# A change to a kernel

A Trainium2 kernel in raw Bass. Each change is traced through the code before it is run; then its result is given, and at the end why.

## The inputs

From the reference program:

~~~python
kernel_name = 'mk_gnn_ffn_d1_gnn_r8_54e299'
~~~

The reference program's inputs, by name, type and shape:

~~~text
x: float32 [1250, 1024]
src: int32 [40000]
dst: int32 [40000]
L0_gnn_rms_w: float32 [1024]
L0_gnn_W_down: float32 [1024, 256]
L0_gnn_Wl: float32 [256, 256]
L0_gnn_Wr: float32 [256, 256]
L0_gnn_att: float32 [4, 64]
L0_gnn_W_up: float32 [256, 1024]
L0_ffn_Wq: float32 [512, 1024]
L0_ffn_keys: float32 [4, 128, 2, 64]
L0_ffn_down_embed: float32 [2048, 1024]
L0_ffn_up_embed: float32 [2048, 1024]
L0_ffn_Wg: float32 [512, 1024]
L0_ffn_Wu: float32 [512, 1024]
L0_ffn_Wd: float32 [1024, 512]
~~~

## The kernel

This version passes the check below. Parts that the changes do not touch are left out, as marked.

~~~python
from contextlib import ExitStack
import concourse.bass as bass
from concourse import mybir
F32 = mybir.dt.float32
BF16 = mybir.dt.bfloat16
I32 = mybir.dt.int32
U32 = mybir.dt.uint32
ALU = mybir.AluOpType
ACT = mybir.ActivationFunctionType
AX = mybir.AxisListType
P = 128
BIG = 3.0e38
def gnn_then_peer_ffn(nc, x, src, dst, rms_w, w_down, w_l, w_r, att, w_up, wq_t, keys_t, down_t, up, wg_t, wu_t,
                      wd_t, out):
    N, D = x.shape
    HID = w_down.shape[1]
    HEADS, HD = att.shape
    NT = -(-N // P)
    LAST = N - (NT - 1) * P
    KD = D // P
    KH = HID // P
    T = 8
    HT = T // 2
    CH = T * P
    NCH = src.shape[0] // CH
    MAXV = NT * NCH + 2
    ROW = HID + HEADS
    SLOT = HD + 1
    NG = NT // 2
    GT = 2 * P
    QH = wq_t.shape[1] // (2 * HEADS)
    NK = keys_t.shape[3]
    TOP = 8
    INTER = wg_t.shape[1]
    KI = INTER // P
    NE = up.shape[0]
    NX = NE // NK
    QE = 4
    EB = NE // P // QE
    KEYP = 2 * HEADS
    assert KD * P == D and NG * 2 == NT and HEADS * HD == HID and NK == P and QH * 2 == P
    with ExitStack() as ctx:
        def sb(name, shape, dt=F32):
            return ctx.enter_context(nc.sbuf_tensor(name, shape, dt))
        def sem(name):
            return ctx.enter_context(nc.semaphore(name))
        xs = sb("xs", [P, NT, D])
        acc_all = sb("acc_all", [P, NT + 1, HEADS, SLOT])
        wup_s = sb("wup_s", [P, KH, D])
        ident = sb("ident", [P, P])
        ident_b = sb("ident_b", [P, P], BF16)
        iota_row = sb("iota_row", [P, P])
        iota_part = sb("iota_part", [P, 1])
        win_base = sb("win_base", [P, NT + 1])
        win_node = sb("win_node", [P, NT + 1])
        stats = sb("stats", [P, NT, 2, 6])
        meanvar = sb("meanvar", [P, NT, 2])
        nrm = sb("nrm", [P, 4, NT])
        pace_act = sb("pace_act", [P, 1])
        pace_dve = sb("pace_dve", [P, 1])
        pace_pool = sb("pace_pool", [P, 2], I32)
        zero_pool = sb("zero_pool", [P, 1], I32)
        WS = KD * INTER
        slot = [sb("slot0", [P, WS]), sb("slot1", [P, WS])]
        keys_s = sb("keys_s", [P, HEADS, 2, NK])
        wq_s = slot[0][:].rearrange("p (k n) -> p k n", k=KD)
        wg_s = slot[1][:].rearrange("p (k n) -> p k n", k=KD)
        AR = 27 * 1024
        arena = sb("arena", [P, AR])
        at = [0]
        def carve(n, dt=F32):
            w = n if dt != BF16 else n // 2
            v = arena[:, at[0]:at[0] + w]
            at[0] += w
            assert at[0] <= AR, at[0]
            return v if dt == F32 else v.bitcast(dt)
        xr3 = carve((NT + 1) * 3 * HID, BF16).rearrange("p (t s n) -> p t s n", t=NT + 1, s=3)
        att_b = carve(KH * HEADS).rearrange("p (k h) -> p k h", k=KH)
        dcol = carve(NCH * T)
        m_all = carve((NT + 1) * HEADS).rearrange("p (t h) -> p t h", t=NT + 1)
        visits = carve(2 * MAXV, I32).rearrange("p (a v) -> p a v", a=2)
        n_pairs = carve(2, I32)
        g_at = at[0]
        xla = carve(NT * ROW).rearrange("p (t n) -> p t n", t=NT)
        xl, al = xla[:, :, 0:HID], xla[:, :, HID:ROW]
        xr = carve(NT * HID).rearrange("p (t n) -> p t n", t=NT)
        s_at = at[0]
        wdn_s = carve(KD * HID).rearrange("p (k n) -> p k n", k=KD)
        wlr_s = carve(KH * 2 * HID).rearrange("p (k n) -> p k n", k=KH)
        zt = carve(KH * GT).rearrange("p (k c) -> p k c", k=KH)
        assert at[0] - s_at >= NT * HID
        s_res = arena[:, s_at:s_at + NT * HID].rearrange("p (t n) -> p t n", t=NT)
        rms_s = carve(KD)
        att_s = carve(HID)
        att2_s = carve(HID)
        dst_i = carve(NCH * T, I32)
        m_self = carve(NT * HEADS, BF16)
        e_self = carve(NT * HEADS)
# ... lines 99 to 102 left out
        visits_n = carve(MAXV)
        chunk_up = carve(NCH * T)
        chunk_dn = carve(NCH * T)
        assert WS >= 4 * D
        xn = slot[1][:, 0:2 * D].rearrange("p (i d) -> p i d", i=2)
        xnt = slot[1][:, 2 * D:4 * D].rearrange("p (k c) -> p k c", k=KD)
        visits_f = slot[1][:, 0:3 * MAXV].rearrange("p (a v) -> p a v", a=3)
        tmp320 = slot[1][:, 3 * MAXV:3 * MAXV + 2 * NCH * T].rearrange("p (a n) -> p a n", a=2)
        at[0] = g_at
        gath = carve(T * ROW).rearrange("p (t n) -> p t n", t=T)
        msg = [carve(T * HID).rearrange("p (t n) -> p t n", t=T) for _ in range(2)]
        wgt = carve(T * HEADS * SLOT).rearrange("p (t n) -> p t n", t=T)
        relu_t = carve(T * HID).rearrange("p (b n) -> p b n", b=2)
        oh_e = carve(T * P).rearrange("p (t n) -> p t n", t=T)
        oh_d = [carve(CH, BF16) for _ in range(2)]
        mask = carve(CH, BF16)
        drow = carve(CH, I32)
        idx = carve(T, I32)
        score_r = carve(2 * HEADS * HT * P, BF16).rearrange("p (b n) -> p b n", b=2)
        fold = carve(HEADS * HT * P, BF16).rearrange("p (h n) -> p h n", h=HEADS)
        dcol_c = [carve(T) for _ in range(2)]
        al_c = carve(T * HEADS)
        e_e = [carve(T * HEADS) for _ in range(2)]
        e_b = carve(T * HEADS, BF16)
        z_e = carve(T * HEADS)
        cmax = carve(HEADS)
        m_w = carve(HEADS, BF16)
# ... lines 130 to 138 left out
        f_at = at[0]
        o_s = carve(2 * HID).rearrange("p (i n) -> p i n", i=2)
        o_t = carve(KH * GT).rearrange("p (k c) -> p k c", k=KH)
        rden = carve(2 * HEADS).rearrange("p (i h) -> p i h", i=2)
# ... lines 143 to 148 left out
        COMP = 2 * HEADS * NK + 2 * HEADS * NX + 1
# ... lines 150 to 171 left out
        def parts(c):
            a, b = HEADS * NK, HEADS * NX
            return (c[:, 0:a].rearrange("p (h n) -> p h n", h=HEADS),
                    c[:, a:2 * a].rearrange("p (h n) -> p h n", h=HEADS),
                    c[:, 2 * a:2 * a + b].rearrange("p (h n) -> p h n", h=HEADS),
                    c[:, 2 * a + b:2 * a + 2 * b].rearrange("p (h n) -> p h n", h=HEADS),
                    c[:, COMP - 1:COMP])
        ps = ctx.enter_context(nc.psum_tensor("ps", [P, 8, 512], F32))
        def banks(a, n=1):
            return ps[:, a:a + n, :].rearrange("p b n -> p (b n)")
        xl_dram = nc.dram_tensor("xl_rows", (NT * P, ROW), F32, kind="Internal").ap()
        comp_dram = nc.dram_tensor("comp_rows", (NT, P, COMP), F32, kind="Internal").ap()
# ... lines 184 to 199 left out
        attb_zero = sem("attb_zero")
        attb_in = sem("attb_in")
        xl_out = sem("xl_out")
        bnd_ready = sem("bnd_ready")
        bnd_ps = sem("bnd_ps")
        sz_ready = sem("sz_ready")
        sp_ready = sem("sp_ready")
        tab_ready = sem("tab_ready")
        drow_in = sem("drow_in")
        idx_in = sem("idx_in")
        drow_free = sem("drow_free")
        idx_free = sem("idx_free")
        idx_seen = sem("idx_seen")
        g_in = [sem("g_in_a"), sem("g_in_b")]
        g_free = [sem("g_free_a"), sem("g_free_b")]
        ohd_ready = sem("ohd_ready")
        mask_ready = sem("mask_ready")
        mw_ready = sem("mw_ready")
        xre_ps = [sem("xre_ps_a"), sem("xre_ps_b")]
        msg_ready = [sem("msg_ready_a"), sem("msg_ready_b")]
        turn_ps = [sem("turn_ps_a"), sem("turn_ps_b")]
        relu_ready = [sem("relu_ready_a"), sem("relu_ready_b")]
        e_ps = sem("e_ps")
# ... lines 223 to 225 left out
        bc_copied = sem("bc_copied")
        fold_done = sem("fold_done")
        m_ready = sem("m_ready")
        me_ps = sem("me_ps")
# ... lines 230 to 273 left out
        yx_added = sem("yx_added")
        out_done = sem("out_done")
        block = ctx.enter_context(nc.Block())
        def phase(eng, n):
            eng.drain()
            eng.sem_inc(phase_done, 1)
            eng.wait_ge(phase_done, 5 * n)
        def run_visits(eng, front, both, last):
            later = eng.value_load(n_pairs[0:1, 1:2], min_val=NT // 2 - 1, max_val=MAXV // 2 - 2)
            front(0, 0)
            with eng.Fori(0, later) as i:
                both(1, 2 * i + 1, 2 * i)
                both(0, 2 * i + 2, 2 * i + 1)
            both(1, 2 * later + 1, 2 * later)
            last(2 * later + 1)
        def window_of(eng, v):
            return eng.value_load(visits[0:1, 0, bass.ds(v, 1)], min_val=0, max_val=NT)
        def chunk_of(eng, v):
            return eng.value_load(visits[0:1, 1, bass.ds(v, 1)], min_val=0, max_val=NCH - 1)
        @block.sync
        def _(sp):
            sp.dma_start(xs[:, 0:NT - 1, :], x[0:(NT - 1) * P, :].rearrange("(t p) d -> p t d", p=P)).then_inc(x_in, 16)
            sp.wait_ge(x_pad0, 1)
            sp.dma_start(xs[0:LAST, NT - 1, :], x[(NT - 1) * P:N, :]).then_inc(x_tail, 16)
            sp.dma_start(wdn_s, w_down.rearrange("(k p) n -> p k n", p=P)).then_inc(gw_in, 16)
            sp.dma_start(rms_s, rms_w).then_inc(gw_in, 16)
            sp.dma_start(wlr_s[:, :, 0:HID], w_l.rearrange("(k p) n -> p k n", p=P)).then_inc(gw_in, 16)
            sp.dma_start(wlr_s[:, :, HID:2 * HID], w_r.rearrange("(k p) n -> p k n", p=P)).then_inc(gw_in, 16)
            sp.dma_start(att_s, att.rearrange("(o h) d -> o (h d)", o=1).broadcast_to((P, HID))).then_inc(ew_in, 16)
            sp.dma_start(dst_i.rearrange("p (c t) -> p c t", t=T), dst.rearrange("(c p t) -> p c t", p=P, t=T)).then_inc(ew_in, 16)
            sp.wait_ge(attb_zero, 1)
# ... lines 305 to 310 left out
            sp.wait_ge(keys_zero, 1)
            for r in range(2):
                for a in range(2):
                    sp.dma_start(keys_s[QH * r:QH * r + QH, 2 * a:2 * a + 2, r, :],
                                 keys_t[:, a, r::2, :]).then_inc(fw_in, 16)
            sp.wait_ge(al_ready, 1)
            sp.dma_start(xl_dram.rearrange("(t p) n -> p t n", p=P), xla).then_inc(xl_out, 16)
            phase(sp, 1)
            sp.dma_start(wg_s, wg_t.rearrange("(k p) n -> p k n", p=P)).then_inc(fw_in, 16)
            def sp_front(par, v, before=None):
                c = chunk_of(sp, v)
                sp.wait_ge(idx_seen, v + 1)
                sp.wait_ge(idx_free, v + 1)
                sp.dma_start(idx, src[bass.ds(c * CH, CH)].rearrange("(p t) -> p t", t=T)).then_inc(idx_in, 16)
                sp.wait_ge(drow_free, v + 1)
                sp.dma_start(drow, dst[bass.ds(c * CH, CH)].rearrange("(o n) -> o n", o=1).broadcast_to((P, CH)))\
                    .then_inc(drow_in, 16)
            run_visits(sp, sp_front, sp_front, lambda v: None)
            phase(sp, 2)
            sp.dma_start(wu_s, wu_t.rearrange("(k p) n -> p k n", p=P)).then_inc(fw2_in, 16)
            sp.dma_start(wd_s, wd_t.rearrange("(k p) n -> p k n", p=P)).then_inc(fw2_in, 16)
            sp.wait_ge(fw2_in, 32)
            phase(sp, 3)
            with sp.Fori(0, NT) as t:
                sp.wait_ge(comp_ready, t + 1)
                sp.dma_start(comp_dram[bass.ds(t, 1), :, :].rearrange("o p n -> p (o n)"), comp).then_inc(comp_out, 16)
            sp.wait_ge(comp_out, 16 * NT + 16)
            phase(sp, 4)
            for q in range(QE):
                with sp.Fori(0, NG) as g:
                    for i in range(2):
                        sp.wait_ge(cmp_free, 2 * NG * q + 2 * g + i + 1)
                        sp.dma_start(cmp_in[:, i, :], comp_dram[bass.ds(2 * g + i, 1), :, :].rearrange("o p n -> p (o n)"))\
                            .then_inc(cmp_in_s[i], 16)
            sp.wait_ge(yx_added, NG * QE)
# ... lines 346 to 349 left out
        def _(pool):
            pool.memset(xs[:, NT - 1, :], 0.0).then_inc(x_pad0, 1)
            pool.memset(keys_s[:], 0.0).then_inc(keys_zero, 1)
            pool.memset(zero_pool[:], 0)
            pool.memset(att_b, 0.0).then_inc(attb_zero, 1)
            pool.memset(ident[:], 0.0).then_inc(const_ready, 1)
            pool.memset(ident_b[:], 0.0).then_inc(const_ready, 1)
            pool.wait_ge(const_ready, 2)
            for m in (ident, ident_b):
                pool.affine_select(out=m[:], in_=m[:], compare_op=ALU.not_equal, fill=1.0, base=0,
                                   pattern=[[-1, P]], channel_multiplier=1).then_inc(const_ready, 1)
            kw = dict(allow_small_or_imprecise_dtypes=True)
            pool.iota(iota_row[:], [[1, P]], base=0, channel_multiplier=0, **kw).then_inc(const_ready, 1)
            pool.iota(iota_part[:], [[0, 1]], base=0, channel_multiplier=1, **kw).then_inc(const_ready, 1)
            pool.iota(win_base[:], [[P, NT + 1]], base=0, channel_multiplier=0, **kw).then_inc(const_ready, 1)
            pool.iota(chunk_up.rearrange("p (c t) -> p c t", t=T), [[1, NCH], [0, T]], base=1, channel_multiplier=0, **kw)\
                .then_inc(const_ready, 1)
            pool.iota(chunk_dn.rearrange("p (c t) -> p c t", t=T), [[-1, NCH], [0, T]], base=NCH, channel_multiplier=0, **kw)\
                .then_inc(const_ready, 1)
            pool.iota(win_node[:], [[P, NT + 1]], base=0, channel_multiplier=1, **kw).then_inc(const_ready, 1)
            pool.iota(visits_n, [[1, MAXV]], base=0, channel_multiplier=0, **kw).then_inc(const_ready, 1)
            pool.wait_ge(const_ready, 11)
            pool.wait_ge(xl_out, 16)
            pool.sem_inc(idx_seen, 1)
            phase(pool, 1)
            def pool_front(par, v, before=None):
                for b in range(2):
                    if b == 0:
                        pool.wait_ge(idx_in, 16 * v + 16)
                    pool.wait_ge(g_free[b], v + 1)
                    pace = pool.tensor_tensor(pace_pool[:, b:b + 1], zero_pool[:], zero_pool[:], ALU.add)
                    if b == 1:
                        pace.then_inc(idx_seen, 1)
                    for t in range(b * HT, b * HT + HT):
                        pool.indirect_dma_start(gath[:, t, :], None, xl_dram[:, :],
                                                bass.IndirectOffsetOnAxis(ap=idx[:, t:t + 1], axis=0)).then_inc(g_in[b], 16)
            run_visits(pool, pool_front, pool_front, lambda v: None)
            for n in (2, 3, 4):
                phase(pool, n)
            def experts(q):
                b = q % 2
                pool.dma_start(slot[2 * b][:, :].rearrange("p (k n) -> p k n", k=KD),
                             down_t[:, q * EB * P:(q + 1) * EB * P].rearrange("(k p) n -> p k n", p=P)).then_inc(dw_in[b], 16)
                pool.dma_start(slot[2 * b + 1][:, :].rearrange("p (k n) -> p k n", k=EB),
                             up[q * EB * P:(q + 1) * EB * P, :].rearrange("(k p) n -> p k n", p=P)).then_inc(dw_in[b], 16)
            for q in range(QE):
                if q >= 2:
                    pool.wait_ge(yx_ps, NG * (q - 1))
                experts(q)
        @block.scalar
        def _(act):
            act.sem_inc(xnt_ready, 1)
            act.wait_ge(var_ready, 1)
            act.activation(nrm[:, 1, :], nrm[:, 0, :], ACT.Sqrt).then_inc(sd_ready, 1)
            act.wait_ge(var_ready, 2)
            act.activation(nrm[:, 3, :], nrm[:, 2, :], ACT.Sqrt).then_inc(sd_ready, 1)
            with act.Fori(0, NG) as g:
                act.wait_ge(xnt_ps, g + 1)
                act.activation(xnt.rearrange("p k c -> p (k c)"), banks(0, 4), ACT.Copy).then_inc(xnt_ready, 1)
            act.wait_ge(sz_ready, 1)
            act.activation(p_self, p_self, ACT.Exp).then_inc(sp_ready, 1)
            act.wait_ge(tab_ready, 1)
            phase(act, 1)
            for s in (*relu_ready, bc_copied, bc_copied):
                act.sem_inc(s, 1)
            def act_front(par, v):
                for b in range(2):
                    act.wait_ge(turn_ps[b], v + 1)
                    act.activation(relu_t[:, b, :], banks(2 * b, 2), ACT.Relu).then_inc(relu_ready[b], 1)
                act.wait_ge(e_ready, v + 1)
                act.activation(e_b, e_e[par], ACT.Copy).then_inc(eb_ready, 1)
                act.wait_ge(fold_done, v + 1)
                for k in range(2 * HEADS):
                    act.wait_ge(bc_ps, 8 * v + k + 1)
                    act.activation(score_r[:, k // HEADS, (k % HEADS) * HT * P:(k % HEADS + 1) * HT * P], banks(4 + k % 2), ACT.Copy)\
                        .then_inc(bc_copied, 1)
            def act_back(v):
                act.wait_ge(m_ready, v + 1)
                act.activation(m_s, m_d, ACT.Exp).then_inc(ms_ready, 1)
                act.wait_ge(z_ready, v + 1)
                act.activation(wgt.rearrange("p t (h s) -> p (t h) s", s=SLOT)[:, :, HD], z_e, ACT.Exp).then_inc(p_ready, 1)
            def act_both(par, v, before):
                act_back(before)
                act_front(par, v)
            run_visits(act, act_front, act_both, act_back)
            phase(act, 2)
            with act.Fori(0, NG) as g:
                act.wait_ge(ot_ps, g + 1)
                act.activation(o_t.rearrange("p k c -> p (k c)"), banks(0), ACT.Copy).then_inc(ot_ready, 1)
            act.wait_ge(var2_ready, 1)
            act.activation(nrm[:, 1, :], nrm[:, 0, :], ACT.Sqrt).then_inc(sd2_ready, 1)
            with act.Fori(0, NG) as g:
                act.wait_ge(ht_ps, g + 1)
                act.activation(pace_act[:], iota_part[:], ACT.Copy)
                act.activation(ht[:, :, bass.ds(g * GT, GT)], banks(0, 4).rearrange("p (k c) -> p k c", k=KD), ACT.Copy)
                act.drain()
                act.sem_inc(ht_ready, 1)
            phase(act, 3)
            act.sem_inc(qt_ready, 1)
            act.sem_inc(sim_ready, 2)
            with act.Fori(0, NG) as g:
                act.wait_ge(q_ps, g + 1)
# ... lines 452 to 466 left out
            phase(act, 4)
            act.sem_inc(st_ready, 1)
            act.sem_inc(sd_act, 1)
            for q in range(QE):
                with act.Fori(0, NG) as g:
# ... lines 472 to 476 left out
        def _(dve):
            dve.wait_ge(x_in, 16)
            dve.wait_ge(x_tail, 16)
            def all_stats():
                with dve.Fori(0, NT) as t:
                    for a in range(2):
                        dve.bn_stats(stats[:, bass.ds(t, 1), a, :].rearrange("p o s -> p (o s)"),
                                     xs[:, bass.ds(t, 1), a * 512:a * 512 + 512].rearrange("p o d -> p (o d)"))
                dve.drain()
                for t in range(NT):
                    dve.bn_aggr(meanvar[:, t, :], stats[:, t, :, :].rearrange("p a s -> p (a s)"))
                dve.drain()
            all_stats()
            dve.tensor_scalar(nrm[:, 0, :], meanvar[:, :, 1], 1e-5, None, ALU.add).then_inc(var_ready, 1)
            dve.wait_ge(sd_ready, 1)
            dve.reciprocal(nrm[:, 1, :], nrm[:, 1, :])
# ... lines 493 to 496 left out
            dve.drain()
            dve.tensor_scalar(nrm[:, 2, :], nrm[:, 2, :], 1e-6, None, ALU.add).then_inc(var_ready, 1)
            dve.wait_ge(gw_in, 64)
            for k in range(KD):
# ... lines 501 to 531 left out
            dve.drain()
            dve.tensor_scalar(al, e_self.rearrange("p (t h) -> p t h", t=NT), 0.2, None, ALU.mult).then_inc(al_ready, 1)
            for t in range(NT):
                dve.scalar_tensor_tensor(s_res[:, t, :].rearrange("p (h d) -> p h d", h=HEADS), acc_all[:, t, :, 0:HD], 0.0,
# ... lines 536 to 577 left out
            dve.wait_ge(bnd_ps, 1)
            dve.tensor_reduce(bnd_t[0:2 * NT, 0:1], ps[0:2 * NT, 7, 0:P], AX.X, ALU.max).then_inc(bnd_ready, 1)
            dve.wait_ge(bnd_ps, 2)
            r0 = bnd_r[0:1, :, :]
            dve.tensor_scalar(r0[:, 1, :], ps[0:1, 7, P:P + NT], 1.0, None, ALU.max)
            dve.tensor_scalar(r0[:, 0, :], ps[0:1, 7, P + NT:P + 2 * NT], -1.0, float(NCH), ALU.mult, ALU.add)
            dve.drain()
            dve.tensor_scalar(r0[:, 2, :], r0[:, 1, :], -1.0, None, ALU.add)
            dve.drain()
            dve.tensor_tensor(r0[:, 0, :], r0[:, 0, :], r0[:, 2, :], ALU.min)
# ... lines 588 to 610 left out
            dve.tensor_tensor(vf[:, 1, :], vf[:, 1, :], vf[:, 2, :], ALU.mult)
            dve.tensor_scalar(vf[:, 0, :], vf[:, 0, :], float(-NT), None, ALU.add)
            dve.drain()
            dve.tensor_tensor(vf[:, 0, :], vf[:, 0, :], vf[:, 2, :], ALU.mult)
            dve.tensor_scalar(r0[:, 4, 1:2], r0[:, 4, 0:1], 0.5, None, ALU.mult)
            dve.drain()
            dve.tensor_scalar(vf[:, 0, :], vf[:, 0, :], float(NT), None, ALU.add)
            dve.tensor_scalar(vf[:, 2, :], vn, 1.0, r0[:, 4, 1:2], ALU.add, ALU.is_le)
            dve.drain()
            dve.tensor_reduce(r0[:, 4, 2:3], vf[:, 2, :], AX.X, ALU.add)
            dve.tensor_copy(visits[0:1, :, :], vf[:, 0:2, :])
            dve.drain()
            dve.tensor_scalar(n_pairs[0:1, 1:2], r0[:, 4, 2:3], -1.0, None, ALU.add)
            dve.drain()
            dve.tensor_copy(n_pairs[0:1, 0:1], r0[:, 4, 2:3]).then_inc(tab_ready, 1)
            for s in (drow_free, idx_free, *g_free, fold_done):
                dve.sem_inc(s, 1)
            phase(dve, 1)
            def dve_one_hots(par, v):
                w, c = window_of(dve, v), chunk_of(dve, v)
                dve.wait_ge(drow_in, 16 * v + 16)
                dve.tensor_scalar(oh_d[par], drow, win_node[:, bass.ds(w, 1)], None, ALU.is_equal).then_inc(ohd_ready, 1)
                dve.tensor_scalar(dcol_c[par], dcol[:, bass.ds(c * T, T)], win_base[:, bass.ds(w, 1)], None, ALU.subtract)
                dve.drain()
                dve.sem_inc(drow_free, 1)
                dve.tensor_scalar(mask, oh_d[par], -1.0, BIG, ALU.add, ALU.mult).then_inc(mask_ready, 1)
            def dve_message(par, v, b):
                h = slice(b * HT, (b + 1) * HT)
                r = slice(b * HT * HEADS, (b + 1) * HT * HEADS)
                dve.wait_ge(g_in[b], 16 * HT * v + 16 * HT)
                dve.wait_ge(xre_ps[b], v + 1)
                dve.tensor_tensor(msg[par][:, h, :], gath[:, h, 0:HID], ps[:, 2 * b:2 * b + 2, :].rearrange("p b (t n) -> p (b t) n", t=2),
                                  ALU.add).then_inc(msg_ready[b], 1)
                dve.tensor_copy(al_c[:, r].rearrange("p (t h) -> p t h", t=HT), gath[:, h, HID:ROW])
                dve.drain()
                dve.sem_inc(g_free[b], 1)
                if b == 1:
                    dve.sem_inc(idx_free, 1)
            def dve_scores(par, v):
                dve.wait_ge(e_ps, v + 1)
                dve.tensor_tensor(e_e[par], al_c, ps[:, 6, 0:T * HEADS], ALU.add).then_inc(e_ready, 1)
            def dve_maxima(v):
                w = window_of(dve, v)
                m_wv = m_all[:, bass.ds(w, 1), :].rearrange("p o h -> p (o h)")
                n = HT * P
                dve.wait_ge(bc_copied, 8 * v + 10)
                dve.tensor_tensor(fold.rearrange("p h n -> p (h n)"), score_r[:, 0, :], score_r[:, 1, :], ALU.max)
                dve.drain()
                dve.sem_inc(fold_done, 1)
                for q in (2, 4):
                    dve.tensor_tensor(fold[:, :, 0:n // q], fold[:, :, 0:n // q], fold[:, :, n // q:2 * n // q], ALU.max)
                    dve.drain()
                dve.tensor_reduce(cmax, fold[:, :, 0:n // 4], AX.X, ALU.max)
                dve.drain()
                dve.tensor_tensor(m_n, cmax, m_wv, ALU.max)
                dve.drain()
                dve.tensor_copy(m_w, m_n).then_inc(mw_ready, 1)
                dve.tensor_tensor(m_d, m_wv, m_n, ALU.subtract).then_inc(m_ready, 1)
                dve.drain()
                dve.tensor_copy(m_wv, m_n)
            def dve_exponents(par, v):
                dve.wait_ge(me_ps, v + 1)
                dve.tensor_tensor(z_e, e_e[par], ps[:, 6, 64:64 + T * HEADS], ALU.subtract)
                dve.drain()
                dve.tensor_scalar(z_e, z_e, 80.0, None, ALU.min).then_inc(z_ready, 1)
            def dve_edge_hots(par):
                for t in range(T):
                    dve.tensor_scalar(oh_e[:, t, :], iota_row[:], dcol_c[par][:, t:t + 1], None, ALU.is_equal)
            def dve_weigh(par, v, b):
                h = slice(b * HT, (b + 1) * HT)
                wv = wgt[:, h, :].rearrange("p t (h s) -> p (t h) s", s=SLOT)
                if b == 0:
                    dve.wait_ge(p_ready, v + 1)
                dve.tensor_tensor(wv[:, :, 0:HD], msg[par][:, h, :].rearrange("p t (h d) -> p (t h) d", h=HEADS),
                                  wv[:, :, HD:SLOT].broadcast_to((P, HT * HEADS, HD)), ALU.mult).then_inc(wg_ready[b], 1)
            def dve_sums(v):
                w = window_of(dve, v)
                av = acc_all[:, bass.ds(w, 1), :, :].rearrange("p o h s -> p (o h) s")
                dve.wait_ge(ms_ready, v + 1)
                dve.tensor_tensor(av, av, m_s.rearrange("p (h o) -> p h o", o=1).broadcast_to((P, HEADS, SLOT)), ALU.mult)
                dve.drain()
                dve.wait_ge(sc_ps, v + 1)
                dve.tensor_tensor(av, av, ps[:, 7, 0:HEADS * SLOT].rearrange("p (h s) -> p h s", h=HEADS), ALU.add)
                dve.drain()
            def dve_front(par, v):
                dve_one_hots(par, v)
                dve_message(par, v, 0)
                dve_message(par, v, 1)
                dve_scores(par, v)
            def dve_both(par, v, before):
                dve_maxima(before)
                dve_one_hots(par, v)
                dve_exponents(1 - par, before)
                dve_edge_hots(1 - par)
                dve_message(par, v, 0)
                dve_weigh(1 - par, before, 0)
                dve_message(par, v, 1)
                dve_weigh(1 - par, before, 1)
                dve_scores(par, v)
                dve_sums(before)
            def dve_last(v):
                dve_maxima(v)
                dve_exponents(1, v)
                dve_edge_hots(1)
                dve_weigh(1, v, 0)
                dve_weigh(1, v, 1)
                dve_sums(v)
            run_visits(dve, dve_front, dve_both, dve_last)
            phase(dve, 2)
            with dve.Fori(0, NG) as g:
                t2 = bass.ds(2 * g, 2)
                dve.tensor_scalar(rden, acc_all[:, t2, :, HD], 1e-16, None, ALU.add)
                dve.drain()
                dve.reciprocal(rden, rden)
                dve.drain()
                for i in range(2):
                    dve.tensor_tensor(o_s[:, i, :].rearrange("p (h d) -> p h d", h=HEADS),
                                             acc_all[:, bass.ds(2 * g + i, 1), :, 0:HD].rearrange("p o h d -> p (o h) d"),
                                             rden[:, i, :].rearrange("p (h o) -> p h o", o=1).broadcast_to((P, HEADS, HD)), ALU.mult)
                for s in range(3):
# ... lines 731 to 737 left out
            all_stats()
            dve.tensor_scalar(nrm[:, 0, :], meanvar[:, :, 1], 1e-5, None, ALU.add).then_inc(var2_ready, 1)
            dve.wait_ge(sd2_ready, 1)
            dve.reciprocal(nrm[:, 3, :], nrm[:, 1, :])
            dve.drain()
            with dve.Fori(0, NG) as g:
                for i in range(2):
                    t = bass.ds(2 * g + i, 1)
                    if i == 0:
                        dve.wait_ge(ht_ready, g + 1)
# ... lines 748 to 750 left out
            phase(dve, 3)
            dve.sem_inc(sim_free, 2)
            dve.sem_inc(mlp_added, 1)
            dve.sem_inc(comp_out, 16)
            with dve.Fori(0, NG) as g:
                dve.wait_ge(silu_ready, g + 1)
# ... lines 757 to 876 left out
        def _(pe):
# ... lines 878 to 898 left out
            pe.wait_ge(bnd_ready, 1)
            pe.transpose(ps[0:2 * NT, 7, 0:P], bnd_p, ident[:]).then_inc(bnd_ps, 1)
            pe.wait_ge(bnd_ready, 2)
            pe.transpose(ps[0:1, 7, P:P + 2 * NT], bnd_t[0:2 * NT, 0:1], ident[0:2 * NT, 0:2 * NT]).then_inc(bnd_ps, 1)
            pe.wait_ge(tab_ready, 1)
            phase(pe, 1)
            def od(par, t):
                return oh_d[par].rearrange("p (e t) -> p t e", t=T)[:, t, :]
            def pe_destinations(par, v):
                w = window_of(pe, v)
                for b in range(2):
                    if b == 0:
                        pe.wait_ge(ohd_ready, v + 1)
                    pe.wait_ge(relu_ready[b], v + 1)
                    for t in range(HT):
                        for s in range(3):
                            last = pe.matmul(ps[:, 2 * b + t // 2, (t % 2) * HID:(t % 2 + 1) * HID], od(par, b * HT + t),
                                             xr3[:, bass.ds(w, 1), s, :].rearrange("p o n -> p (o n)"),
                                             start=(s == 0), stop=(s == 2))
                    last.then_inc(xre_ps[b], 1)
            def pe_turn(par, v, b):
                pe.wait_ge(msg_ready[b], v + 1)
                for k in range(KH):
                    for t in range(HT):
                        last = pe.transpose(ps[:, 2 * b + k, t * P:(t + 1) * P], msg[par][:, b * HT + t, k * P:(k + 1) * P], ident[:])
                last.then_inc(turn_ps[b], 1)
            def pe_scores(v):
                for b in range(2):
                    pe.wait_ge(relu_ready[b], v + 2)
                    for t in range(HT):
                        j = (b * HT + t) * HEADS
                        for k in range(KH):
                            a = (k * HT + t) * P
                            last = pe.matmul(ps[:, 6, j:j + HEADS], relu_t[:, b, a:a + P], att_b[:, k, :],
                                             start=(k == 0), stop=(k == KH - 1))
                last.then_inc(e_ps, 1)
                pe.wait_ge(mask_ready, v + 1)
                for b in range(2):
                    if b == 0:
                        pe.wait_ge(eb_ready, v + 1)
                    for h in range(HEADS):
                        k = b * HEADS + h
                        pe.wait_ge(bc_copied, 8 * v + k + 1)
                        o = banks(4 + k % 2)
                        pe.matmul(o.rearrange("p (t e) -> p t e", t=HT), ident_b[:],
                                  mask.rearrange("p (e t) -> p t e", t=T)[:, b * HT:(b + 1) * HT, :],
                                  start=True, stop=False, skip_group_check=True)
                        for t in range(HT):
                            j = (b * HT + t) * HEADS + h
                            last = pe.matmul(o[:, t * P:(t + 1) * P], e_b[:, j:j + 1].broadcast_to((P, P)), ident_b[:],
                                             start=False, stop=(t == HT - 1), skip_group_check=True)
                        last.then_inc(bc_ps, 1)
            def pe_maxima(par, v):
                pe.wait_ge(mw_ready, v + 1)
                for t in range(T):
                    j = 64 + t * HEADS
                    last = pe.matmul(ps[:, 6, j:j + HEADS], od(par, t), m_w, start=True, stop=True)
                last.then_inc(me_ps, 1)
            def pe_sums(v, b):
                pe.wait_ge(wg_ready[b], v + 1)
                for t in range(b * HT, (b + 1) * HT):
                    last = pe.matmul(ps[:, 7, 0:HEADS * SLOT], oh_e[:, t, :], wgt[:, t, :], start=(t == 0), stop=(t == T - 1))
                if b == 1:
                    last.then_inc(sc_ps, 1)
            def pe_front(par, v):
                pe_destinations(par, v)
                pe_turn(par, v, 0)
                pe_turn(par, v, 1)
                pe_scores(v)
            def pe_both(par, v, before):
                pe_maxima(1 - par, before)
                pe_destinations(par, v)
                pe_turn(par, v, 0)
                pe_sums(before, 0)
                pe_turn(par, v, 1)
                pe_sums(before, 1)
                pe_scores(v)
            def pe_last(v):
                pe_maxima(1, v)
                pe_sums(v, 0)
                pe_sums(v, 1)
            run_visits(pe, pe_front, pe_both, pe_last)
            phase(pe, 2)
            pe.wait_ge(fw_in, 7 * 16)
            with pe.Fori(0, NG) as g:
                pe.wait_ge(o_ready, g + 1)
# ... lines 985 to 996 left out
            pe.wait_ge(x1_ready, NG)
            pe.sem_inc(ht_ready, 1)
            with pe.Fori(0, NG) as g:
                pe.wait_ge(h_ready, g + 1)
# ... lines 1001 to 1006 left out
            with pe.Fori(0, NG) as g:
                hg = ht[:, :, bass.ds(g * GT, GT)]
                def turned(a, w, m):
                    for j in range(m):
                        for k in range(KD):
                            last = pe.matmul(banks(a, 2)[:, j * GT:(j + 1) * GT], w[:, k, j * P:(j + 1) * P], hg[:, k, :],
                                             start=(k == 0), stop=(k == KD - 1))
                    return last
# ... lines 1015 to 1060 left out
def kernel(x, src, dst, L0_gnn_rms_w, L0_gnn_W_down, L0_gnn_Wl, L0_gnn_Wr, L0_gnn_att, L0_gnn_W_up, L0_ffn_Wq,
# ... lines 1062 to 1088 left out
    args = [nc.dram_tensor(k, v.shape, mybir.dt.from_np(v.dtype), kind="ExternalInput").ap() for k, v in arrays.items()]
    out = nc.dram_tensor("out", x.shape, mybir.dt.float32, kind="ExternalOutput").ap()
# ... lines 1091 to 1094 left out
~~~

## The check

Each version is built for the chip and then run in the instruction-level simulator with its race detector on. The run must end, and the outputs must be finite and agree with the reference within bounds. A version can fail by a data race, a semaphore race, a deadlock, NaN or inf, wrong values, a read of memory that it has not written, or a refusal by the build. The simulator fills memory that was never written with NaN and refuses most reads of bytes that still belong to an earlier tile.

## Change 1, to the kernel above

~~~diff
--- before.py
+++ after.py
@@ -58,7 +58,7 @@
         nrm = sb("nrm", [P, 4, NT])
         pace_act = sb("pace_act", [P, 1])
         pace_dve = sb("pace_dve", [P, 1])
-        pace_pool = sb("pace_pool", [P, 2], I32)
+        pace_pool = sb("pace_pool", [P, 4], I32)
         zero_pool = sb("zero_pool", [P, 1], I32)
         WS = KD * INTER
         slot = [sb("slot0", [P, WS]), sb("slot1", [P, WS])]
@@ -109,7 +109,7 @@
         visits_f = slot[1][:, 0:3 * MAXV].rearrange("p (a v) -> p a v", a=3)
         tmp320 = slot[1][:, 3 * MAXV:3 * MAXV + 2 * NCH * T].rearrange("p (a n) -> p a n", a=2)
         at[0] = g_at
-        gath = carve(T * ROW).rearrange("p (t n) -> p t n", t=T)
+        gath = [carve(T * ROW).rearrange("p (t n) -> p t n", t=T) for _ in range(2)]
         msg = [carve(T * HID).rearrange("p (t n) -> p t n", t=T) for _ in range(2)]
         wgt = carve(T * HEADS * SLOT).rearrange("p (t n) -> p t n", t=T)
         relu_t = carve(T * HID).rearrange("p (b n) -> p b n", b=2)
@@ -117,7 +117,7 @@
         oh_d = [carve(CH, BF16) for _ in range(2)]
         mask = carve(CH, BF16)
         drow = carve(CH, I32)
-        idx = carve(T, I32)
+        idx = [carve(T, I32) for _ in range(2)]
         score_r = carve(2 * HEADS * HT * P, BF16).rearrange("p (b n) -> p b n", b=2)
         fold = carve(HEADS * HT * P, BF16).rearrange("p (h n) -> p h n", h=HEADS)
         dcol_c = [carve(T) for _ in range(2)]
@@ -206,11 +206,11 @@
         sp_ready = sem("sp_ready")
         tab_ready = sem("tab_ready")
         drow_in = sem("drow_in")
-        idx_in = sem("idx_in")
+        idx_in = [sem("idx_in_0"), sem("idx_in_1")]
         drow_free = sem("drow_free")
         idx_free = sem("idx_free")
         idx_seen = sem("idx_seen")
-        g_in = [sem("g_in_a"), sem("g_in_b")]
+        g_in = [[sem("g_in_0a"), sem("g_in_0b")], [sem("g_in_1a"), sem("g_in_1b")]]
         g_free = [sem("g_free_a"), sem("g_free_b")]
         ohd_ready = sem("ohd_ready")
         mask_ready = sem("mask_ready")
@@ -280,11 +280,11 @@
             eng.wait_ge(phase_done, 5 * n)
         def run_visits(eng, front, both, last):
             later = eng.value_load(n_pairs[0:1, 1:2], min_val=NT // 2 - 1, max_val=MAXV // 2 - 2)
-            front(0, 0)
+            front(0, 0, 0)
             with eng.Fori(0, later) as i:
-                both(1, 2 * i + 1, 2 * i)
-                both(0, 2 * i + 2, 2 * i + 1)
-            both(1, 2 * later + 1, 2 * later)
+                both(1, 2 * i + 1, i, 2 * i)
+                both(0, 2 * i + 2, i + 1, 2 * i + 1)
+            both(1, 2 * later + 1, later, 2 * later)
             last(2 * later + 1)
         def window_of(eng, v):
             return eng.value_load(visits[0:1, 0, bass.ds(v, 1)], min_val=0, max_val=NT)
@@ -317,11 +317,11 @@
             sp.dma_start(xl_dram.rearrange("(t p) n -> p t n", p=P), xla).then_inc(xl_out, 16)
             phase(sp, 1)
             sp.dma_start(wg_s, wg_t.rearrange("(k p) n -> p k n", p=P)).then_inc(fw_in, 16)
-            def sp_front(par, v, before=None):
+            def sp_front(par, v, n, before=None):
                 c = chunk_of(sp, v)
                 sp.wait_ge(idx_seen, v + 1)
                 sp.wait_ge(idx_free, v + 1)
-                sp.dma_start(idx, src[bass.ds(c * CH, CH)].rearrange("(p t) -> p t", t=T)).then_inc(idx_in, 16)
+                sp.dma_start(idx[par], src[bass.ds(c * CH, CH)].rearrange("(p t) -> p t", t=T)).then_inc(idx_in[par], 16)
                 sp.wait_ge(drow_free, v + 1)
                 sp.dma_start(drow, dst[bass.ds(c * CH, CH)].rearrange("(o n) -> o n", o=1).broadcast_to((P, CH)))\
                     .then_inc(drow_in, 16)
@@ -370,19 +370,19 @@
             pool.iota(visits_n, [[1, MAXV]], base=0, channel_multiplier=0, **kw).then_inc(const_ready, 1)
             pool.wait_ge(const_ready, 11)
             pool.wait_ge(xl_out, 16)
-            pool.sem_inc(idx_seen, 1)
+            pool.sem_inc(idx_seen, 2)
             phase(pool, 1)
-            def pool_front(par, v, before=None):
+            def pool_front(par, v, n, before=None):
                 for b in range(2):
                     if b == 0:
-                        pool.wait_ge(idx_in, 16 * v + 16)
+                        pool.wait_ge(idx_in[par], 16 * n + 16)
                     pool.wait_ge(g_free[b], v + 1)
-                    pace = pool.tensor_tensor(pace_pool[:, b:b + 1], zero_pool[:], zero_pool[:], ALU.add)
+                    pace = pool.tensor_tensor(pace_pool[:, 2 * par + b:2 * par + b + 1], zero_pool[:], zero_pool[:], ALU.add)
                     if b == 1:
                         pace.then_inc(idx_seen, 1)
                     for t in range(b * HT, b * HT + HT):
-                        pool.indirect_dma_start(gath[:, t, :], None, xl_dram[:, :],
-                                                bass.IndirectOffsetOnAxis(ap=idx[:, t:t + 1], axis=0)).then_inc(g_in[b], 16)
+                        pool.indirect_dma_start(gath[par][:, t, :], None, xl_dram[:, :],
+                                                bass.IndirectOffsetOnAxis(ap=idx[par][:, t:t + 1], axis=0)).then_inc(g_in[par][b], 16)
             run_visits(pool, pool_front, pool_front, lambda v: None)
             for n in (2, 3, 4):
                 phase(pool, n)
@@ -412,7 +412,7 @@
             phase(act, 1)
             for s in (*relu_ready, bc_copied, bc_copied):
                 act.sem_inc(s, 1)
-            def act_front(par, v):
+            def act_front(par, v, n):
                 for b in range(2):
                     act.wait_ge(turn_ps[b], v + 1)
                     act.activation(relu_t[:, b, :], banks(2 * b, 2), ACT.Relu).then_inc(relu_ready[b], 1)
@@ -428,9 +428,9 @@
                 act.activation(m_s, m_d, ACT.Exp).then_inc(ms_ready, 1)
                 act.wait_ge(z_ready, v + 1)
                 act.activation(wgt.rearrange("p t (h s) -> p (t h) s", s=SLOT)[:, :, HD], z_e, ACT.Exp).then_inc(p_ready, 1)
-            def act_both(par, v, before):
+            def act_both(par, v, n, before):
                 act_back(before)
-                act_front(par, v)
+                act_front(par, v, n)
             run_visits(act, act_front, act_both, act_back)
             phase(act, 2)
             with act.Fori(0, NG) as g:
@@ -623,7 +623,7 @@
             dve.tensor_scalar(n_pairs[0:1, 1:2], r0[:, 4, 2:3], -1.0, None, ALU.add)
             dve.drain()
             dve.tensor_copy(n_pairs[0:1, 0:1], r0[:, 4, 2:3]).then_inc(tab_ready, 1)
-            for s in (drow_free, idx_free, *g_free, fold_done):
+            for s in (drow_free, idx_free, idx_free, *g_free, *g_free, fold_done):
                 dve.sem_inc(s, 1)
             phase(dve, 1)
             def dve_one_hots(par, v):
@@ -634,14 +634,14 @@
                 dve.drain()
                 dve.sem_inc(drow_free, 1)
                 dve.tensor_scalar(mask, oh_d[par], -1.0, BIG, ALU.add, ALU.mult).then_inc(mask_ready, 1)
-            def dve_message(par, v, b):
+            def dve_message(par, v, n, b):
                 h = slice(b * HT, (b + 1) * HT)
                 r = slice(b * HT * HEADS, (b + 1) * HT * HEADS)
-                dve.wait_ge(g_in[b], 16 * HT * v + 16 * HT)
+                dve.wait_ge(g_in[par][b], 16 * HT * n + 16 * HT)
                 dve.wait_ge(xre_ps[b], v + 1)
-                dve.tensor_tensor(msg[par][:, h, :], gath[:, h, 0:HID], ps[:, 2 * b:2 * b + 2, :].rearrange("p b (t n) -> p (b t) n", t=2),
+                dve.tensor_tensor(msg[par][:, h, :], gath[par][:, h, 0:HID], ps[:, 2 * b:2 * b + 2, :].rearrange("p b (t n) -> p (b t) n", t=2),
                                   ALU.add).then_inc(msg_ready[b], 1)
-                dve.tensor_copy(al_c[:, r].rearrange("p (t h) -> p t h", t=HT), gath[:, h, HID:ROW])
+                dve.tensor_copy(al_c[:, r].rearrange("p (t h) -> p t h", t=HT), gath[par][:, h, HID:ROW])
                 dve.drain()
                 dve.sem_inc(g_free[b], 1)
                 if b == 1:
@@ -692,19 +692,19 @@
                 dve.wait_ge(sc_ps, v + 1)
                 dve.tensor_tensor(av, av, ps[:, 7, 0:HEADS * SLOT].rearrange("p (h s) -> p h s", h=HEADS), ALU.add)
                 dve.drain()
-            def dve_front(par, v):
+            def dve_front(par, v, n):
                 dve_one_hots(par, v)
-                dve_message(par, v, 0)
-                dve_message(par, v, 1)
+                dve_message(par, v, n, 0)
+                dve_message(par, v, n, 1)
                 dve_scores(par, v)
-            def dve_both(par, v, before):
+            def dve_both(par, v, n, before):
+                dve_one_hots(par, v)
                 dve_maxima(before)
-                dve_one_hots(par, v)
+                dve_message(par, v, n, 0)
+                dve_message(par, v, n, 1)
                 dve_exponents(1 - par, before)
                 dve_edge_hots(1 - par)
-                dve_message(par, v, 0)
                 dve_weigh(1 - par, before, 0)
-                dve_message(par, v, 1)
                 dve_weigh(1 - par, before, 1)
                 dve_scores(par, v)
                 dve_sums(before)
@@ -932,6 +932,7 @@
                             last = pe.matmul(ps[:, 6, j:j + HEADS], relu_t[:, b, a:a + P], att_b[:, k, :],
                                              start=(k == 0), stop=(k == KH - 1))
                 last.then_inc(e_ps, 1)
+            def pe_score_rows(v):
                 pe.wait_ge(mask_ready, v + 1)
                 for b in range(2):
                     if b == 0:
@@ -960,19 +961,21 @@
                     last = pe.matmul(ps[:, 7, 0:HEADS * SLOT], oh_e[:, t, :], wgt[:, t, :], start=(t == 0), stop=(t == T - 1))
                 if b == 1:
                     last.then_inc(sc_ps, 1)
-            def pe_front(par, v):
+            def pe_front(par, v, n):
                 pe_destinations(par, v)
                 pe_turn(par, v, 0)
                 pe_turn(par, v, 1)
                 pe_scores(v)
-            def pe_both(par, v, before):
+                pe_score_rows(v)
+            def pe_both(par, v, n, before):
+                pe_destinations(par, v)
                 pe_maxima(1 - par, before)
-                pe_destinations(par, v)
                 pe_turn(par, v, 0)
+                pe_turn(par, v, 1)
+                pe_scores(v)
                 pe_sums(before, 0)
-                pe_turn(par, v, 1)
                 pe_sums(before, 1)
-                pe_scores(v)
+                pe_score_rows(v)
             def pe_last(v):
                 pe_maxima(1, v)
                 pe_sums(v, 0)
~~~

### Trace

1. The diff, in order.
- `pace_pool`: 2 to 4 columns.
- `gath`, `idx`: one buffer to two, chosen by `par`. `idx_in` becomes two semaphores, `g_in` four.
- `run_visits`: passes a per-parity trip number `n`.
- `sp_front`, `pool_front`: use the parity buffers and counts. `idx_seen` starts at 2.
- `act_front`, `act_both`: signatures only.
- DVE start credits: `idx_free` and both `g_free` are given twice.
- `dve_message`: parity buffers, count in `n`.
- `dve_both`: `dve_one_hots(v)` moves ahead of `dve_maxima(before)`, and both messages move ahead of `dve_exponents(before)`.
- PE: `pe_score_rows` is split from `pe_scores`. `pe_destinations(v)` moves ahead of `pe_maxima(before)`, and the two `pe_sums` fall between `pe_scores(v)` and `pe_score_rows(v)`.

2. Space. `banks(2 * b, 2)` against `HT * HID` gives HID = 256, and `8 * v` against `2 * HEADS` gives HEADS = 4. ROW is therefore 260, and a second `gath` costs 8·260 = 2080 words. A second `idx` costs 8. `AR` is 27648 words. The visible edge-phase carves after `g_at` come to about 19,200 words. Lines 130 to 138 are not printed, so the total cannot be formed. Nothing printed shows an overflow.

3. Trip numbers. The first front is par 0, v 0, n 0. For i = 0: par 1, v 1, n 0; then par 0, v 2, n 1. For i = 3: v 7, n 3; then v 8, n 4. The last is v = 2·later+1, n = later. In every case v = 2n + par, so `16 * n + 16` counts exactly the index loads of that parity. All four engines that take `n` carry it in their signatures; SP and Pool pass `front` as `both`, and the fourth argument lands on `before`. This agrees.

4. Can `idx[par]` be overwritten while gathers still use it? The load of v waits `idx_free >= v + 1`. Two credits plus one per finished message means messages 0 to v-2 have ended. For v = 2 that is message 0, which waited on all its gathers: `16 * HT * 0 + 64` on each half. `idx_seen >= 3` likewise needs the pace of visit 0, issued after Pool waited on `idx_in[0]`. The Trainium skill's DMA page states that completion is known only from the full semaphore count, and that in-flight slots should have separate semaphores. The parity semaphores satisfy that. Closed.

5. Can `gath[par]` be overwritten under DVE? Pool waits `g_free[b] >= v + 1`: two credits, plus messages through v-2. `dve.drain()` precedes `dve.sem_inc(g_free[b], 1)`, so both reads have finished. For v = 2, message 0 is needed. Each `g_in[par][b]` gets 64 per visit, and the next 64 begin only after the former count was consumed. Closed. The pace columns `2 * par + b` run 0 to 3 within four.

6. Does the new order deadlock? DVE at v = 1 issues one-hots(1) and maxima(0). PE can do `pe_destinations(1)`, then `pe_maxima(0)` after `mw_ready`. Messages(1) need `xre_ps`, already available. ACT's `act_back(0)` gets `m_ready` from maxima, then `z_ready` from exponents, which follow the messages and need `me_ps`. ACT then does the relu, PE the scores, and weigh feeds `pe_sums(0)`. `pe_score_rows(1)` needs `eb_ready`, obtained from `dve_scores(1)`, which needs `e_ps` and comes after the weighs. No cycle appears.

7. What does one-hots(v) overwrite in its earlier place? `oh_d[par]` is double. Its last readers are `pe_destinations(v-2)` and `pe_maxima(v-2)`; DVE waited `me_ps` for v-2 in the previous trip's exponents. `dcol_c[par]` is read and written on DVE alone, with later drains. `drow` is guarded by `drow_in` and `drow_free`. These three close.

8. `mask` has one buffer: `mask = carve(CH, BF16)`. Is its reader finished? PE reads it in `pe_score_rows(before)`: `pe.wait_ge(mask_ready, v + 1)`, then eight matmuls with `mask.rearrange(...)` as moving operand, each row ending at `bc_ps`. Formerly `dve_maxima(before)` came first with `dve.wait_ge(bc_copied, 8 * v + 10)`, meaning two credits plus all eight rows of `before` copied, hence all its mask reads done. That wait now follows the mask write.

9. Run for v = 1. DVE ends the front with `dve_scores(0)`: it waits `e_ps >= 1`, writes `e_e[0]` and increments `e_ready`. It enters `dve_both(1, 1, 0, 0)` and at once runs one-hots(1): `drow_in >= 32`, then `mask` written. `drow_in` 32 depends on `drow_free >= 2`, given in one-hots(0), on `idx_seen >= 2`, and on `idx_free >= 2`, which the two starting credits alone meet. None comes after `pe_score_rows(0)`. Meanwhile PE needs `eb_ready >= 1`, which ACT gives only after `e_ready`, before its first score row, and then must do eight rows paced by ACT's copies through banks 4 and 5. DVE's mask write is therefore unordered with PE's reads of mask(0), and is likely to fall among them.

10. Do middle trips add an edge? For v = 2, DVE ends the previous trip with `dve_sums(0)`, waiting `sc_ps >= 1`. PE raises `sc_ps` in `pe_sums(0, 1)`, which is now placed before `pe_score_rows(1)`. Then one-hots(2) overwrites `mask` while `pe_score_rows(1)` still lies ahead. No edge is found, and the last visit in `both` has the same shape. A late read would also take the wrong visit's mask.

11. Is there a second hazard at bank 6? `dve_exponents(before)` reads `ps[:, 6, 64:...]` and now follows both messages(v). `pe_scores(v)` writes `ps[:, 6, j:j + HEADS]` after only `relu_ready`, which follows `msg_ready`. Exponents stand after the messages on DVE, so nothing makes PE's write wait for that read. The Trainium skill's PSUM page says TensorE writing and VectorE reading one bank and quadrant collide even at different columns. The columns are disjoint, so this is a bank conflict without stale data, and it is possible rather than likely, since turns and relus intervene.

12. Remaining places. `al_c` is rewritten by messages(v) only after `dve_scores(before)` on the same engine, with drains between. `oh_e` is rewritten after `sc_ps` of the earlier visit. `fold` and `score_r` keep their `fold_done` and `bc_copied` guards. `msg[1 - par]` is still intact for weigh.

13. Weighing. The double buffering of gathers and indices is sound. The single `mask` lost the wait that protected it, on every visit after the first, and this conflict exists on any schedule because no edge orders it. The bank 6 overlap is second and of the same kind. Wrong values could follow, but the race detector should report the `mask` access first. The forecast is a data race.

Verdict before the run: it fails with a data race (chance of passing: 4 in 100).

### Result

The version failed with a data race.

~~~text
RaceCondition: Single-core race (core 0)
WRITE(arena) without proper synchronization with prior op READ(arena) which is PE instruction #249, but this WRITE is only synchronized with PE instructions through #238.
Prior Instruction I-3212 :  PE Matmult wait:S[bc_copied]>=3 out=[dt.float32@ps_set+2048:[[4096, 128], [1, 512]]] in=[dt.bfloat16@arena_set+39668:[[55296, 128], [1, 4], [8, 128]], dt.bfloat16@ident_b_set:[[128, 128], [1, 128]]] start_tensor_calc=True stop_tensor_calc=False tile_size=(128, 128) tile_position=(0, 0) 
Current Instruction I-1412 : DVE TensorScalarPtr out=[dt.bfloat16@arena_set+39668:[[55296, 128], [1, 1024]]] in=[dt.bfloat16@arena_set+38644:[[55296, 128], [1, 1024]], -1, 300000000000000000000000000000000000000] op0=AluOpType.add reverse0=False op1=AluOpType.mult reverse1=False apply_transpose=False is_tensor_scalar_addr=False is_scalar_tensor_tensor=False is_tensor_tensor_scan=False negate_second_output=False  update:S[mask_ready]++1
  Fil
~~~

## Trying a fix

Steps 8 to 10 found it: I-1412 is DVE's `mask` write, #249/I-3212 PE's read in `pe_score_rows`, #238 the last PE instruction ordered. The write needs `bc_copied >= 8 * v + 2`, and `mask` alone lacks it. Step 11's bank 6 overlap needs `z_ready` before `pe_scores(v)`.

~~~diff
--- before.py
+++ after.py
@@ -634,4 +634,5 @@
                 dve.drain()
                 dve.sem_inc(drow_free, 1)
+                dve.wait_ge(bc_copied, 8 * v + 2)
                 dve.tensor_scalar(mask, oh_d[par], -1.0, BIG, ALU.add, ALU.mult).then_inc(mask_ready, 1)
             def dve_message(par, v, n, b):
@@ -973,4 +974,5 @@
                 pe_turn(par, v, 0)
                 pe_turn(par, v, 1)
+                pe.wait_ge(z_ready, before + 1)
                 pe_scores(v)
                 pe_sums(before, 0)
~~~

Two credits plus eight copies per earlier visit make `8 * v + 2`, so every earlier read of `mask` has ended. Those rows need only `dve_scores(before)` and the previous `fold_done`, both already issued. PE's new wait needs `dve_exponents(before)`, whose `me_ps` and `xre_ps` PE raises earlier, so no cycle forms. No space is added. The left-out lines and a fault hidden behind the first report remain the risk; a pass is likely. Chance of passing: 87 in 100.

The patched version passed the check.

The run confirms that the count `8 * v + 2` orders the `mask` write; it was not run on a chip. That wait cures the fault and holds back only the `mask` write: the rest of `dve_one_hots(par, v)` stays ahead of it, and `dve_maxima(before)` waits for the same count next. The `z_ready` hunk, not tested alone, is redundant: "Step 11's bank 6 overlap needs `z_ready`" is false. "Those rows need only" omits `mask_ready`, raised earlier. No other printed place needs mending.

## Why change 1 failed

A write must be ordered after every earlier read of its bytes; the message states the rule. Before the change, `dve_maxima(before)` stood ahead of `dve_one_hots(par, v)`, and its wait on `bc_copied` protected `mask`. A run on a chip could go wrong too: the Trainium skill's overview calls unsynchronised access to the same memory a real hazard, and rows could take the next visit's mask. How far outputs would move is not run.

The trace in hindsight. The forecast of the trace was right, for the right cause. Steps 8 and 9 decided it.

Step 11 is false: "nothing makes PE's write wait for that read". `act_both` runs `act_back(before)` first, which waits `z_ready`. DVE raises that after the bank 6 subtraction and a drain. Only then does ACT do the relus for v, and `pe_scores(v)` waits `relu_ready[b]` at v + 2, one credit plus v + 1 relus. Step 6 had most of this chain. Step 13 repeats the error: "The bank 6 overlap is second". The try took it over, so its wait on `z_ready` in the patched version states an order that ACT already gave.

Step 3's "All four engines" should be five: SP, Pool, ACT, DVE and PE.

Step 2 left open whether the arena holds everything. It does: `carve` asserts `at[0] <= AR`, and the build reached the simulator.

To carry over. When a block is moved earlier on one engine, list each buffer it writes, double ones included, and find what ordered the write after the last read of those bytes on another engine. Check that this wait, or another chain, still orders the write after that read. Before calling an overlap unordered, follow chains through a third engine, here DVE to ACT to PE.
